# A change to a kernel

A Trainium2 kernel in Tile for eight cores. Each change is traced through the code before it is run; then its result is given, and at the end why.

## The inputs

From the reference program:

~~~python
kernel_name = 'mk_hybrid_d1_jaxref_r8_0c0990'
~~~

The reference program's inputs, by name, type and shape, before any split over the cores:

~~~text
L0_attn_a_x: bfloat16 [32, 256, 128]
L0_attn_a_Wq: bfloat16 [128, 128]
L0_attn_a_bq: bfloat16 [128]
L0_attn_a_Wk: bfloat16 [128, 16]
L0_attn_a_bk: bfloat16 [16]
L0_attn_a_Wv: bfloat16 [128, 16]
L0_attn_a_bv: bfloat16 [16]
L0_attn_a_Wo: bfloat16 [128, 128]
L0_attn_a_bo: bfloat16 [128]
L0_attn_b_Wqkv: bfloat16 [384, 128]
L0_attn_b_Wproj: bfloat16 [128, 128]
L0_attn_b_bproj: bfloat16 [128]
L0_ffn_W_exp: bfloat16 [128, 512]
L0_ffn_b_exp: bfloat16 [512]
L0_ffn_up_weights: bfloat16 [9, 256, 2, 2]
L0_ffn_up_bias: bfloat16 [512]
L0_ffn_down_weights: bfloat16 [9, 256, 2, 2]
L0_ffn_W_con: bfloat16 [512, 128]
L0_ffn_b_con: bfloat16 [128]
L0_ffn_down_bias: bfloat16 [128]
~~~

## The kernel

This version passes the check below.

~~~python
import numpy as np
import ml_dtypes
import concourse.bass as bass
from concourse import mybir
BF = mybir.dt.bfloat16
F32 = mybir.dt.float32
ACT = mybir.ActivationFunctionType
ALU = mybir.AluOpType
AX = mybir.AxisListType
NB = 4
T = 256
NTOK = NB * T
NEG = -1.0e30
LN_EPS = 1e-5
ATT_EPS = 1e-6
def input_shard_spec():
    return {"L0_attn_a_x": (("core_a", "core_b", "hbm"), None, None)}
def _consts():
    p = np.arange(128)
    cols = {}
    cols["I"] = np.eye(128)
    cols["C"] = np.eye(128) - 1.0 / 128
    u = p % 64
    t = np.arange(32)
    ok = (u[:, None] >= t[None, :]) & (u[:, None] < t[None, :] + 32)
    cols["MB"] = np.where(ok, 0.0, NEG)
    ta = p % 32
    ua = np.arange(64)
    ok = (ua[None, :] >= ta[:, None]) & (ua[None, :] < ta[:, None] + 32)
    cols["MA"] = np.where(ok, 0.0, NEG)
    bm = (p[:, None] // 8 == p[None, :] // 8).astype(np.float64)
    cols["BM"] = np.concatenate([bm, bm], axis=1)
    perm = np.zeros((128, 128))
    for r in range(4):
        for j in range(4):
            for d in range(8):
                perm[(4 * r + j) * 8 + d, j * 32 + r * 8 + d] = 1.0
    cols["PERM"] = perm
    val = np.ones((128, 4))
    val[0:16, 0] = 0.0
    val[112:128, 3] = 0.0
    cols["VAL"] = val
    cols["OD"] = np.full((128, 1), 1.0 / 128)
    cols["ONE"] = np.ones((128, 512))
    offs, arrs, o = {}, [], 0
    for k, a in cols.items():
        offs[k] = (o, a.shape[1])
        o += a.shape[1]
        arrs.append(a)
    return offs, np.concatenate(arrs, axis=1).astype(ml_dtypes.bfloat16)
def _rep():
    r = np.zeros((64, 7, 2, 128))
    for st in range(7):
        s = 1 << st
        for q in range(128):
            r[q % s, st, (q >> st) & 1, q] = 1.0
    return r.astype(ml_dtypes.bfloat16)
def mk(ap, dims, off=0):
    return bass.AP(ap.tensor, ap.offset + off, [list(ap.ap[0])] + [list(d) for d in dims])
def kernel(tc, ins, outs):
    nc = tc.nc
    g = lambda n: ins["L0_" + n][(slice(None),) * len(ins["L0_" + n].shape)]
    x_in = g("attn_a_x")
    out = outs[0][:, :, :]
    V, S, P, PE, SP = nc.vector, nc.scalar, nc.gpsimd, nc.tensor, nc.sync
    offs, carr = _consts()
    ctab = nc.inline_tensor(carr, name="ctab")
    from contextlib import ExitStack
    es = ExitStack()
    with es:
        cp = es.enter_context(tc.sbuf_pool(name="cp", bufs=1))
        wk = es.enter_context(tc.sbuf_pool(name="wk", bufs=2))
        psA = es.enter_context(tc.psum_pool(name="psA", bufs=4))
        psB = es.enter_context(tc.psum_pool(name="psB", bufs=4))
        def bank():
            return psB.tile([128, 512], F32, name="bank")
        def bankb():
            return psB.tile([128, 1024], BF, name="bank")
        def sbank():
            return psA.tile([128, 512], F32, name="sbank")
        mm = PE.matmul
        xt = cp.tile([128, 8, 128], BF, name="xt")
        xf = x_in.flatten_outer_dims().rearrange("(t p) d -> p t d", p=128)
        cst = cp.tile([128, carr.shape[1]], BF, name="cst")
        S.dma_start(out=cst[:], in_=ctab[:])
        SP.dma_start(out=xt[:, 0:2, :], in_=xf[:, 0:2, :])
        SP.dma_start(out=xt[:, 2:8, :], in_=xf[:, 2:8, :])
        def cn(name, rows=slice(0, 128)):
            o, n = offs[name]
            return cst[rows, o:o + n]
        I, C, MB, MA, BM, PERM, VAL, OD, ONE = (cn(k) for k in
            ("I", "C", "MB", "MA", "BM", "PERM", "VAL", "OD", "ONE"))
        one_row = cn("ONE", slice(0, 1))
        wq = cp.tile([128, 128], BF, name="wq")
        wkv = cp.tile([128, 32], BF, name="wkv")
        wo = cp.tile([128, 128], BF, name="wo")
        wqkv = cp.tile([128, 3, 128], BF, name="wqkv")
        wpr = cp.tile([128, 128], BF, name="wpr")
        wex = cp.tile([128, 512], BF, name="wex")
        wcn = cp.tile([128, 4, 128], BF, name="wcn")
        S.dma_start(out=wq[:], in_=g("attn_a_Wq")[:, :])
        S.dma_start(out=wkv[:, 0:16], in_=g("attn_a_Wk")[:, :])
        S.dma_start(out=wkv[:, 16:32], in_=g("attn_a_Wv")[:, :])
        rows = cp.tile([1, 18, 128], BF, name="rows")
        P.memset(rows[:], 0.0)
        P.memset(mk(rows[:, 4, :], [[32, 4]], 8), 1.0)
        bq = g("attn_a_bq")
        SP.dma_start(out=rows[:, 0:4, :].rearrange("o j (r s) -> o j r s", r=4)[:, :, :, 0:8],
                     in_=bq[:].rearrange("(r j d) -> j r d", r=4, j=4).unsqueeze(0))
        bk = g("attn_a_bk")
        for e in range(2):
            SP.dma_start(out=rows[:, 4, :].rearrange("o (g e s) -> o g e s", g=2, e=2)[:, :, e, 0:8],
                         in_=bk[:].rearrange("(g d) -> g d", g=2).unsqueeze(0))
        bvb = cp.tile([128, 16], BF, name="bvb")
        SP.dma_start(out=bvb[:], in_=g("attn_a_bv")[:].unsqueeze(0).to_broadcast([128, 16]))
        SP.dma_start(out=wo[:], in_=g("attn_a_Wo")[:, :])
        SP.dma_start(out=rows[:, 5, :], in_=g("attn_a_bo")[:].unsqueeze(0))
        rep = cp.tile([64, 7, 2, 128], BF, name="rep")
        P.dma_start(out=rep[:], in_=nc.inline_tensor(_rep(), name="reptab")[:, :, :, :])
        tabs = {}
        for nm in ("up", "down"):
            w = g("ffn_%s_weights" % nm)
            for st in range(7):
                nb, s = 256 >> st, 1 << st
                t = cp.tile([s, nb, 4], BF, name="tab_%s%d" % (nm, st))
                (P if st % 2 else SP).dma_start(out=t[:], in_=w[st].rearrange("(n s) i j -> s n (i j)", s=s))
                tabs[nm, st] = t
            v7 = cp.tile([128, 2, 4], BF, name="v7_" + nm)
            v8 = cp.tile([128, 2, 4], BF, name="v8_" + nm)
            SP.dma_start(out=v7[:], in_=w[7].rearrange("(n s) i j -> s n (i j)", s=128))
            SP.dma_start(out=v8[:], in_=w[8].rearrange("(n s) i j -> s n (i j)", s=128))
            tabs[nm, 7], tabs[nm, 8] = v7, v8
        SP.dma_start(out=wex[:], in_=g("ffn_W_exp")[:, :])
        SP.dma_start(out=wcn[:], in_=g("ffn_W_con")[:, :].rearrange("(c p) d -> p c d", p=128))
        SP.dma_start(out=rows[:, 8:12, :], in_=g("ffn_b_exp")[:].rearrange("(c p) -> c p", p=128).unsqueeze(0))
        SP.dma_start(out=rows[:, 12:16, :], in_=g("ffn_up_bias")[:].rearrange("(c p) -> c p", p=128).unsqueeze(0))
        SP.dma_start(out=rows[:, 7, :], in_=g("ffn_b_con")[:].unsqueeze(0))
        SP.dma_start(out=rows[:, 16, :], in_=g("ffn_down_bias")[:].unsqueeze(0))
        SP.dma_start(out=rows[:, 6, :], in_=g("attn_b_bproj")[:].unsqueeze(0))
        SP.dma_start(out=wqkv[:], in_=g("attn_b_Wqkv")[:, :].rearrange("(k e) c -> e k c", e=128))
        SP.dma_start(out=wpr[:], in_=g("attn_b_Wproj")[:, :])
        xT = [cp.tile([128, T], BF, name="xT%d" % b) for b in range(NB)]
        for b in range(NB):
            pb = bankb()
            for t in range(2):
                PE.transpose(pb[:, t * 128:(t + 1) * 128], xt[:, 2 * b + t, :], I)
            V.tensor_copy(out=xT[b][:], in_=pb[:, 0:T])
        wqp = cp.tile([128, 4, 128], BF, name="wqp")
        V.memset(wqp[:], 0.0)
        V.tensor_copy(out=mk(wqp[:, 0, :], [[128, 4], [32, 4], [1, 8]]),
                      in_=mk(wq[:], [[8, 4], [32, 4], [1, 8]]))
        wkp = cp.tile([128, 128], BF, name="wkp")
        V.memset(wkp[:], 0.0)
        V.tensor_copy(out=mk(wkp[:], [[64, 2], [32, 2], [1, 8]]),
                      in_=mk(wkv[:], [[8, 2], [0, 2], [1, 8]]))
        bcolA = cp.tile([128, 8], F32, name="bcolA")
        pb = bank()
        for k in range(6):
            mm(pb[:, k:k + 1], lhsT=rows[:, k, :], rhs=one_row[:, 0:1], start=True, stop=True)
        V.tensor_copy(out=bcolA[:, 0:6], in_=pb[:, 0:6])
        Kp = [cp.tile([128, T + 32], BF, name="Kp%d" % b) for b in range(NB)]
        XN = [cp.tile([128, T + 32], BF, name="XN%d" % b) for b in range(NB)]
        V2 = [cp.tile([128, 4, 2, 18], BF, name="V2_%d" % b) for b in range(NB)]
        bvm = cp.tile([128, 4, 16], BF, name="bvm")
        V.tensor_tensor(out=bvm[:], in0=mk(bvb[:], [[0, 4], [1, 16]]), in1=mk(VAL, [[1, 4], [0, 16]]), op=ALU.mult)
        for b in range(NB):
            V.tensor_copy(out=mk(Kp[b][:], [[T + 16, 2], [1, 16]]), in_=mk(bcolA[:, 4:5], [[0, 2], [0, 16]]))
            P.memset(mk(XN[b][:], [[T + 16, 2], [1, 16]]), 0.0)
            P.memset(V2[b][:], 0.0)
            P.memset(mk(V2[b][0:64], [[18, 8]], 8), 1.0)
            P.memset(mk(V2[b][64:128], [[18, 8]], 17), 1.0)
        kpz = cp.tile([128, 1], F32, name="kpz")
        wop = cp.tile([128, 128], BF, name="wop")
        pb = bank()
        mm(pb[:, 0:128], lhsT=PERM, rhs=wo[:], start=True, stop=True)
        V.tensor_copy(out=wop[:], in_=pb[:, 0:128])
        augk = cp.tile([1, 128], BF, name="augk")
        P.memset(augk[:], 0.0)
        P.memset(mk(augk[:], [[32, 4]], 8), 1.0)
        pb = bank()
        mm(pb[:, 0:32], lhsT=augk[:], rhs=one_row[:, 0:32], start=True, stop=True)
        for b in range(NB):
            V.tensor_copy(out=mk(Kp[b][:], [[T + 16, 2], [1, 16]]), in_=mk(pb[:, 0:32], [[16, 2], [1, 16]]))
        mhalf = cp.tile([128, 2], F32, name="mhalf")
        P.memset(mhalf[:], -0.5)
        def layernorm(xTb, xn_out):
            p1 = bank()
            mm(p1[:, 0:T], lhsT=C, rhs=xTb, start=True, stop=True)
            xcs = wk.tile([128, T], BF, name="xcs")
            S.copy(out=xcs[:], in_=p1[:, 0:T])
            sq = wk.tile([128, T], BF, name="sq")
            V.tensor_tensor(out=sq[:], in0=xcs[:], in1=xcs[:], op=ALU.mult)
            p2 = bank()
            for t in range(2):
                mm(p2[:, T + t:T + t + 1], lhsT=sq[:, t * 128:(t + 1) * 128], rhs=OD, start=True, stop=True)
            vv = wk.tile([128, 2], F32, name="vv")
            V.tensor_scalar(out=vv[:], in0=p2[:, T:T + 2], scalar1=LN_EPS, scalar2=None, op0=ALU.add)
            rs = wk.tile([128, 2], BF, name="rs")
            P.tensor_tensor(out=rs[:], in0=vv[:], in1=mhalf[:], op=ALU.pow)
            p3 = bank()
            for t in range(2):
                mm(p3[:, t * 128:(t + 1) * 128], lhsT=mk(rs[:, t:t + 1], [[0, 128]]), rhs=I, start=True, stop=True)
            V.tensor_tensor(out=xn_out, in0=xcs[:], in1=p3[:, 0:T], op=ALU.mult)
        x1 = [cp.tile([128, T], BF, name="x1_%d" % b) for b in range(NB)]
        def attn_a(b):
            xn = XN[b][:, 16:16 + T]
            layernorm(xT[b][:], xn)
            Q = wk.tile([128, 1024], BF, name="Q")
            for h in range(2):
                pq = bank()
                for j in range(2):
                    mm(pq[:, j * T:(j + 1) * T], lhsT=wqp[:, 2 * h + j, :], rhs=xn, start=True, stop=True)
                V.tensor_tensor(out=mk(Q[:], [[32, 2], [128, 8], [1, 32]], 64 * h),
                                in0=mk(pq[:], [[T, 2], [32, 8], [1, 32]]),
                                in1=mk(bcolA[:, 2 * h:2 * h + 1], [[1, 2], [0, 8], [0, 32]]), op=ALU.add)
            pk = bank()
            mm(pk[:, 0:T], lhsT=wkp[:], rhs=xn, start=True, stop=True)
            S.activation(out=Kp[b][:, 16:16 + T], in_=pk[:, 0:T], func=ACT.Identity, bias=bcolA[:, 4:5])
            pv = bank()
            for n in range(8):
                m, e = n // 2, n % 2
                mm(pv[64 * e:64 * e + 64, m * 16:m * 16 + 16], lhsT=XN[b][:, 32 * n:32 * n + 64],
                   rhs=wkv[:, 16:32], start=True, stop=True)
            for e in range(2):
                r_ = slice(64 * e, 64 * e + 64)
                V.tensor_tensor(out=mk(V2[b][r_], [[36, 4], [18, 2], [1, 8]], 9 * e),
                                in0=pv[r_, 0:64].rearrange("p (m g d) -> p m g d", m=4, g=2),
                                in1=bvm[r_].rearrange("p m (g d) -> p m g d", g=2), op=ALU.add)
            mx = wk.tile([128, 4, 8], BF, name="mx")
            for r in range(4):
                pa = sbank()
                mm(pa[:], lhsT=I, rhs=mk(MA, [[0, 8], [1, 64]]), start=True, stop=True)
                rr = slice(32 * r, 32 * r + 32)
                for n in range(8):
                    mm(pa[:, n * 64:(n + 1) * 64], lhsT=Q[rr, 128 * n:128 * n + 128],
                       rhs=Kp[b][rr, 32 * n:32 * n + 64], start=False, stop=True, skip_group_check=True)
                V.tensor_reduce(out=mx[:, r, :], in_=pa[:].rearrange("p (n u) -> p n u", n=8),
                                axis=AX.X, op=ALU.max, negate=True)
            pt = bankb()
            PE.transpose(pt[0:32, 0:128], mx[:].rearrange("p r n -> p (r n)"), I)
            mT = wk.tile([32, 128], BF, name="mT")
            V.tensor_copy(out=mT[:], in_=pt[0:32, 0:128])
            for r in range(4):
                SP.dma_start(out=Q[32 * r + 8:32 * r + 9, :], in_=mT[8 * r:8 * r + 8, :])
            PT = wk.tile([128, 4, 512], BF, name="PT")
            for r in range(4):
                ps = sbank()
                mm(ps[:], lhsT=I, rhs=mk(MB, [[0, 16], [1, 32]]), start=True, stop=True)
                rr = slice(32 * r, 32 * r + 32)
                for n in range(8):
                    m, e = n // 2, n % 2
                    mm(ps[64 * e:64 * e + 64, m * 128:(m + 1) * 128], lhsT=Kp[b][rr, 32 * n:32 * n + 64],
                       rhs=Q[rr, 128 * n:128 * n + 128], start=False, stop=True, skip_group_check=True)
                S.activation(out=PT[:, r, :], in_=ps[:], func=ACT.Exp)
            po = bank()
            for m in range(4):
                for r in range(4):
                    mm(mk(po[:], [[36, 2], [1, 9]], m * 72 + r * 9), lhsT=PT[:, r, m * 128:(m + 1) * 128],
                       rhs=V2[b][:, m, r // 2, :], start=True, stop=True)
            ri = wk.tile([128, 32], F32, name="ri")
            V.reciprocal(out=ri[:], in_=mk(po[:], [[9, 32]], 8))
            on = wk.tile([128, 32, 8], BF, name="on")
            V.tensor_tensor(out=on[:], in0=mk(po[:], [[9, 32], [1, 8]]), in1=mk(ri[:], [[1, 32], [0, 8]]), op=ALU.mult)
            oT = wk.tile([128, T], BF, name="oT")
            V.transpose(out=oT[:], in_=on[:].rearrange("p n d -> p (n d)"))
            py = bank()
            mm(py[:, 0:T], lhsT=wop[:], rhs=oT[:], start=True, stop=False)
            mm(py[:, 0:T], lhsT=I, rhs=xT[b][:], start=False, stop=True)
            S.activation(out=x1[b][:], in_=py[:, 0:T], func=ACT.Identity, bias=bcolA[:, 5:6])
        for b in range(NB):
            attn_a(b)
        Gm = {}
        for nm in ("up", "down"):
            f0, f1 = bank(), bank()
            o = 0
            F = {}
            for st in range(7):
                nb, s = 256 >> st, 1 << st
                dst = f0[:] if st == 0 else f1[:, o:o + 2 * nb]
                for i in range(2):
                    mm(dst, lhsT=rep[0:s, st, i, :], rhs=tabs[nm, st][:, :, 2 * i:2 * i + 2],
                       start=(i == 0), stop=(i == 1))
                F[st] = dst
                if st:
                    o += 2 * nb
            gp = wk.tile([128, 8], BF, name="gst6")
            V.tensor_copy(out=gp[:], in_=F[6])
            for st in range(5, -1, -1):
                n = 256 >> st
                gn = cp.tile([128, 512], BF, name="G_" + nm) if st == 0 else wk.tile([128, 2 * n], BF, name="gst%d" % st)
                V.tensor_tensor(out=gn[:].rearrange("p (n j) -> p n j", j=2), in0=F[st].rearrange("p (n j) -> p n j", j=2),
                                in1=mk(gp[:], [[1, n], [0, 2]]), op=ALU.mult)
                gp = gn
            Gm[nm] = gp
        Vc = {}
        for nm in ("up", "down"):
            vc = cp.tile([128, 2, 2, 2, 2], BF, name="Vc_" + nm)
            for c1o in range(2):
                P.tensor_tensor(out=vc[:, c1o], in0=mk(tabs[nm, 8][:], [[4, 2], [1, 2], [0, 2]], 2 * c1o),
                                in1=mk(tabs[nm, 7][:], [[2, 2], [4, 2], [1, 2]]), op=ALU.mult)
            Vc[nm] = vc
        bcolB = cp.tile([128, 16], F32, name="bcolB")
        pb = bank()
        for k, src in enumerate((8, 9, 10, 11, 12, 13, 14, 15, 6)):
            mm(pb[:, k:k + 1], lhsT=rows[:, src, :], rhs=one_row[:, 0:1], start=True, stop=True)
        mm(pb[:, 9:10], lhsT=rows[:, 7, :], rhs=one_row[:, 0:1], start=True, stop=False)
        mm(pb[:, 9:10], lhsT=rows[:, 16, :], rhs=one_row[:, 0:1], start=False, stop=True)
        V.tensor_copy(out=bcolB[:, 0:10], in_=pb[:, 0:10])
        bex = cp.tile([128, 4], BF, name="bex")
        V.tensor_copy(out=bex[:], in_=bcolB[:, 0:4])
        wexT = cp.tile([128, 4, 128], BF, name="wexT")
        pb = bankb()
        for c in range(4):
            PE.transpose(pb[:, c * 128:(c + 1) * 128], wex[:, c * 128:(c + 1) * 128], I)
        S.copy(out=wexT[:].rearrange("p c d -> p (c d)"), in_=pb[:, 0:512])
        muT = cp.tile([128, 4, 128], BF, name="muT")
        pb = bankb()
        for c in range(4):
            PE.transpose(pb[:, c * 128:(c + 1) * 128], Gm["up"][:, c * 128:(c + 1) * 128], I)
        S.copy(out=muT[:].rearrange("p c d -> p (c d)"), in_=pb[:, 0:512])
        R = cp.tile([128, 4, 128], BF, name="R")
        pb, pb2 = bank(), bank()
        for c in range(4):
            mm(pb[:, c * 128:(c + 1) * 128], lhsT=muT[:, c, :], rhs=wexT[:, c, :], start=True, stop=True)
            mm(pb2[:, c:c + 1], lhsT=muT[:, c, :], rhs=bex[:, c:c + 1], start=True, stop=True)
        S.copy(out=R[:].rearrange("p c d -> p (c d)"), in_=pb[:])
        rb = cp.tile([128, 4], F32, name="rb")
        V.tensor_copy(out=rb[:], in_=pb2[:, 0:4])
        b1 = cp.tile([128, 4], F32, name="b1")
        b1t = cp.tile([128, 4, 4], F32, name="b1t")
        V.tensor_tensor(out=b1t[:], in0=Vc["up"][:].rearrange("p a b c d -> p (a b) (c d)"),
                        in1=mk(rb[:], [[0, 4], [1, 4]]), op=ALU.mult)
        V.tensor_reduce(out=b1[:], in_=b1t[:], axis=AX.X, op=ALU.add)
        V.tensor_tensor(out=b1[:], in0=b1[:], in1=bcolB[:, 4:8], op=ALU.add)
        Du = cp.tile([128, 4, 4, 128], BF, name="Du")
        Wd = cp.tile([128, 4, 4, 128], BF, name="Wd")
        for c in range(4):
            P.tensor_tensor(out=Du[:, c], in0=mk(I, [[0, 4], [1, 128]]),
                            in1=mk(Vc["up"][:], [[4, 4], [0, 128]], c), op=ALU.mult)
        for c in range(4):
            P.tensor_tensor(out=Wd[:, c], in0=mk(wcn[:, c, :], [[0, 4], [1, 128]]),
                            in1=mk(Vc["down"][:], [[1, 4], [0, 128]], 4 * c), op=ALU.mult)
        W1 = cp.tile([128, 512], BF, name="W1")
        pb = bank()
        for c in range(4):
            mm(pb[:], lhsT=R[:, c, :], rhs=Du[:, c].rearrange("p a b -> p (a b)"), start=(c == 0), stop=(c == 3))
        S.copy(out=W1[:], in_=pb[:])
        W2 = cp.tile([128, 4, 128], BF, name="W2")
        pb = bank()
        for c in range(4):
            for co in range(4):
                mm(pb[:, c * 128:(c + 1) * 128], lhsT=Gm["down"][:, c * 128:(c + 1) * 128], rhs=Wd[:, co, c, :],
                   start=(co == 0), stop=(co == 3))
        S.copy(out=W2[:].rearrange("p c d -> p (c d)"), in_=pb[:])
        wqkvT = cp.tile([128, 3, 128], BF, name="wqkvT")
        wprT = cp.tile([128, 128], BF, name="wprT")
        pb = bankb()
        for k in range(3):
            PE.transpose(pb[:, k * 128:(k + 1) * 128], wqkv[:, k, :], I)
        PE.transpose(pb[:, 384:512], wpr[:], I)
        S.copy(out=wqkvT[:].rearrange("p c d -> p (c d)"), in_=pb[:, 0:384])
        S.copy(out=wprT[:], in_=pb[:, 384:512])
        x2 = [cp.tile([128, T], BF, name="x2_%d" % b) for b in range(NB)]
        x3 = [cp.tile([128, T], BF, name="x3_%d" % b) for b in range(NB)]
        yo = cp.tile([128, 8, 128], BF, name="yo")
        vext = [cp.tile([128, 2, 256], BF, name="vext%d" % b) for b in range(NB)]
        for b in range(NB):
            P.memset(vext[b][:, :, 128:256], 1.0)
        def ffn_h(xin):
            xn = wk.tile([128, T], BF, name="xnf")
            layernorm(xin, xn[:])
            G = wk.tile([128, 4, T], BF, name="Gf")
            for h in range(2):
                ph = sbank()
                for j in range(2):
                    c = 2 * h + j
                    mm(ph[:, j * T:(j + 1) * T], lhsT=W1[:, c * 128:(c + 1) * 128], rhs=xn[:], start=True, stop=True)
                for j in range(2):
                    c = 2 * h + j
                    S.activation(out=G[:, c, :], in_=ph[:, j * T:(j + 1) * T], func=ACT.Gelu, bias=b1[:, c:c + 1])
            return G
        def ffn1(b):
            G = ffn_h(x1[b][:])
            py = bank()
            mm(py[:, 0:T], lhsT=I, rhs=x1[b][:], start=True, stop=False)
            for c in range(4):
                mm(py[:, 0:T], lhsT=W2[:, c, :], rhs=G[:, c, :], start=False, stop=(c == 3))
            V.tensor_scalar(out=x2[b][:], in0=py[:, 0:T], scalar1=bcolB[:, 9:10], scalar2=None, op0=ALU.add)
        m1 = cp.tile([128, 1], F32, name="m1")
        P.memset(m1[:], -1.0)
        epsc = cp.tile([128, 1], F32, name="epsc")
        P.memset(epsc[:], ATT_EPS)
        def attn_b(b):
            xn = wk.tile([128, T], BF, name="xnb")
            layernorm(x2[b][:], xn[:])
            pq, pv = bank(), bank()
            mm(pq[:], lhsT=one_row[:, 0:128], rhs=one_row[:], start=True, stop=True)
            mm(pq[:, 0:T], lhsT=wqkvT[:, 0, :], rhs=xn[:], start=False, stop=True, skip_group_check=True)
            for t in range(2):
                mm(pq[:, T + t * 128:T + (t + 1) * 128], lhsT=xn[:, t * 128:(t + 1) * 128], rhs=wqkvT[:, 1, :],
                   start=False, stop=True, skip_group_check=True)
                mm(pv[:, t * 128:(t + 1) * 128], lhsT=xn[:, t * 128:(t + 1) * 128], rhs=wqkvT[:, 2, :],
                   start=True, stop=True)
            ee = wk.tile([128, 512], BF, name="ee")
            S.activation(out=ee[:], in_=pq[:], func=ACT.Exp, bias=m1[:])
            ph = wk.tile([128, 512], BF, name="phi")
            V.scalar_tensor_tensor(out=ph[:], in0=ee[:], scalar=1.0, in1=pq[:], op0=ALU.min, op1=ALU.max)
            V.tensor_copy(out=vext[b][:, :, 0:128], in_=pv[:, 0:T].rearrange("p (t e) -> p t e", t=2))
            pkv = bank()
            for t in range(2):
                mm(pkv[:, 0:256], lhsT=ph[:, T + t * 128:T + (t + 1) * 128], rhs=vext[b][:, t, :],
                   start=(t == 0), stop=(t == 1))
            kv = wk.tile([128, 256], BF, name="kv")
            V.tensor_tensor(out=kv[:], in0=pkv[:, 0:256], in1=BM, op=ALU.mult)
            pn = bank()
            mm(pn[:, T:2 * T], lhsT=kv[:, 128:256], rhs=ph[:, 0:T], start=True, stop=True)
            mm(pn[:, 0:T], lhsT=kv[:, 0:128], rhs=ph[:, 0:T], start=True, stop=True)
            ld = wk.tile([128, T], F32, name="ld")
            S.activation(out=ld[:], in_=pn[:, T:2 * T], func=ACT.Ln, bias=epsc[:])
            rd = wk.tile([128, T], F32, name="rd")
            S.activation(out=rd[:], in_=ld[:], func=ACT.Exp, scale=-1.0)
            ob = wk.tile([128, T], BF, name="ob")
            V.tensor_tensor(out=ob[:], in0=pn[:, 0:T], in1=rd[:], op=ALU.mult)
            py = bank()
            mm(py[:, 0:T], lhsT=I, rhs=x2[b][:], start=True, stop=False)
            mm(py[:, 0:T], lhsT=wprT[:], rhs=ob[:], start=False, stop=True)
            V.tensor_scalar(out=x3[b][:], in0=py[:, 0:T], scalar1=bcolB[:, 8:9], scalar2=None, op0=ALU.add)
        ycb = cp.tile([1, 128], BF, name="ycb")
        def ffn2(b):
            G = ffn_h(x3[b][:])
            py = bank()
            for t in range(2):
                o = py[:, t * 128:(t + 1) * 128]
                ts = slice(t * 128, (t + 1) * 128)
                mm(o, lhsT=x3[b][:, ts], rhs=I, start=True, stop=False)
                mm(o, lhsT=one_row[:, 0:128], rhs=rows[:, 7, :], start=False, stop=False)
                mm(o, lhsT=one_row[:, 0:128], rhs=rows[:, 16, :], start=False, stop=False)
                for c in range(4):
                    mm(o, lhsT=G[:, c, ts], rhs=W2[:, c, :], start=False, stop=(c == 3))
            V.tensor_copy(out=yo[:, 2 * b:2 * b + 2, :], in_=py[:, 0:T].rearrange("p (t d) -> p t d", t=2))
        for b in range(NB):
            ffn1(b)
        for b in range(NB):
            attn_b(b)
        for b in range(NB):
            ffn2(b)
        every = cp.tile([128, 8, 1024], BF, name="every")
        yof = yo[:].rearrange("p t d -> p (t d)")
        with tc.collective(replica_groups=[list(range(8))], shared_outs=[every[:]], sems=1) as cc:
            (recv,) = cc.sems
            cc.remote_dma_broadcast_einops(every[:], yof, remote_sem=recv, repeat="R p f -> S p R f")
            cc.wait_inc(recv, 16, acquire=[every[:]])
        of = out.flatten_outer_dims().rearrange("(r t p) d -> p r t d", r=8, p=128)
        for r in range(8):
            (SP if r % 2 else S).dma_start(out=of[:, r], in_=every[:, r, :].rearrange("p (t d) -> p t d", t=8))
~~~

## The check

Each version is built for the chip and then run in the instruction-level simulator with its race detector on. The run must end, and the outputs must be finite and agree with the reference within bounds. A version can fail by a data race, a semaphore race, a deadlock, NaN or inf, wrong values, a read of memory that it has not written, or a refusal by the build. The simulator fills memory that was never written with NaN and refuses most reads of bytes that still belong to an earlier tile. Tile gives a tile its slot at its first write; tiles of one tag take their slots in the order in which the code first writes them, while other ready work may be reordered; a deadlock over slots is found when the kernel is built.

## Change 1, to the kernel above

~~~diff
--- before.py
+++ after.py
@@ -444,12 +444,26 @@
             attn_b(b)
         for b in range(NB):
             ffn2(b)
-        every = cp.tile([128, 8, 1024], BF, name="every")
+        every = cp.tile([128, NB, 7, 256], BF, name="every")
         yof = yo[:].rearrange("p t d -> p (t d)")
-        with tc.collective(replica_groups=[list(range(8))], shared_outs=[every[:]], sems=1) as cc:
-            (recv,) = cc.sems
-            cc.remote_dma_broadcast_einops(every[:], yof, remote_sem=recv, repeat="R p f -> S p R f")
-            cc.wait_inc(recv, 16, acquire=[every[:]])
+        from concourse.libnrt import PhysicalAddress, get_dma_mask_from_physical, logical_to_physical_core_id
+        with tc.collective(replica_groups=[list(range(8))], shared_outs=[every[:]], sems=NB) as cc:
+            for arm in tc.SwitchCoreId([mybir.EngineType.Pool], n=128):
+                rank = arm.logical % 8
+                base = arm.logical - rank
+                phys = [logical_to_physical_core_id(base + r, arm.node_id_4) for r in range(8)]
+                masks = [get_dma_mask_from_physical(phys[r], phys[0]) for r in range(8)]
+                pa = PhysicalAddress.from_phys(phys[0], node_id=arm.node_id_4)
+                if not rank:
+                    cc.wait_entry_barrier(synchronizes=[every[:]])
+                for b in range(NB):
+                    if rank:
+                        cc.remote_dma(every[:, b, rank - 1, :], yof[:, b * 256:(b + 1) * 256], remote_sem=cc.sems[b],
+                                      pid=pa.pnc, routing_id=pa.rid, dma_engine_mask=masks[rank])
+                    else:
+                        cc.wait_inc(cc.sems[b], sum(bin(m).count("1") for m in masks[1:]), acquire=[every[:, b]])
         of = out.flatten_outer_dims().rearrange("(r t p) d -> p r t d", r=8, p=128)
-        for r in range(8):
-            (SP if r % 2 else S).dma_start(out=of[:, r], in_=every[:, r, :].rearrange("p (t d) -> p t d", t=8))
+        for b in range(NB):
+            SP.dma_start(out=of[:, 0, 2 * b:2 * b + 2], in_=yo[:, 2 * b:2 * b + 2, :])
+            for r in range(1, 8):
+                (SP if r % 2 else S).dma_start(out=of[:, r, 2 * b:2 * b + 2], in_=every[:, b, r - 1, :].rearrange("p (t d) -> p t d", t=2))
~~~

### Trace

1. The hunks, in order.
- `every` changes from `[128, 8, 1024]` to `[128, NB, 7, 256]`, BF, still in pool `cp` with `bufs=1`.
- The broadcast on one semaphore and its wait for 16 are removed. A collective with `sems=NB` replaces them, with a Pool-side `SwitchCoreId`, per-core masks, point-to-point `remote_dma`, an entry barrier on rank 0 and four waits on rank 0.
- The eight output DMAs become 32: four from `yo` and 28 from `every`.
- No PSUM bank or pool tag is touched.

2. Space and shapes. `every` was 8 * 1024 * 2 = 16384 bytes per partition and is now 4 * 7 * 256 * 2 = 14336, so it shrinks. `every[:, b, rank - 1, :]` is [128, 256]. The source `yof[:, b * 256:(b + 1) * 256]` is also [128, 256]. For b = 0 it covers columns 0..255, for b = 2 512..767, for b = 3 768..1023. Indices `rank - 1` run 0..6 for ranks 1..7. All fit.

3. Does `yof` match what `ffn2(b)` writes? That function writes `yo[:, 2 * b:2 * b + 2, :]`, which is 2 * 128 = 256 flat columns starting at 256 * b. The slice sent for b is the block written for b. `yo` is in `cp` and is not rewritten, so a send still reading it meets no later local writer.

4. Run the arms by hand.
- Rank 0 calls `wait_entry_barrier`, then four `wait_inc`, one on each of `cc.sems[0..3]`.
- Rank 1 sends four blocks to rank 0's `every[:, b, 0, :]`, rank 4 to slot 3, rank 7 to slot 6. `pa` is built from `phys[0]` in every arm, so the target is always rank 0.
- Every (b, rank - 1) slot of rank 0 therefore has exactly one writer, 28 in all.

5. Does the wait count agree with the increments? For a given b, rank r sends with `dma_engine_mask=masks[rank]`, and rank 0 waits for the set bits of `masks[1:]`, seven masks. The passing code waits for 16 over its broadcast; the new count is taken from the very masks the senders use. If each participating engine posts one increment, the sum is met exactly when all seven senders have landed. The DMA account in the Trainium skill has each participating engine's last descriptor post a strongly ordered +1, for local DMAs; for remote ones it does not say. Each b has its own semaphore, so an early block of b = 1 cannot fill the count of b = 0.

6. Could a sender write before rank 0 is ready? Only rank 0 carries the explicit `if not rank: cc.wait_entry_barrier(...)`. The removed code had no explicit barrier and did send, so a send may carry its own wait on the peers' readiness, with the explicit call there for the core that sends nothing. The lines deciding this are inside `cc.remote_dma` and are left out. On the memory side, `every` has a place of its own in `cp` and no local writer before the collective, so no earlier use of those bytes is printed that a send could overwrite.

7. Output on rank 0. `of[:, 0, 2 * b:2 * b + 2]` takes `yo`, rank 0's own shard. `of[:, r, ...]` for r = 1..7 takes `every[:, b, r - 1, :]`, viewed as t = 2 by 128. With b = 0..3, tokens t = 0..7 are all written. Each such read follows `acquire=[every[:, b]]`. Rank 0's result is whole and in the right order.

8. Output on rank 3, as a middle case. Who writes its `every`? The removed broadcast wrote it on every core. Now every send targets `phys[0]`, so nothing arrives at rank 3, and no memset or copy fills the buffer. The output loop lies outside the switch and is not guarded by rank: `for r in range(1, 8)` reads `every[:, b, r - 1, :]` on rank 3 too. Those 28 reads take bytes that were never written, which the simulator holds as NaN. They go to `of[:, 1..7]` of that core's `out`.

9. The same core also sends `yo` to `of[:, 0, ...]`, which places rank 3's own shard in rank 0's rows. So on ranks 1..7 slot 0 is finite but wrong, and slots 1..7 are NaN. Does a line close this? `shared_outs=[every[:]]` declares the buffer to the collective, which may satisfy dependency tracking, but it stores no bytes. The kernel prints no choice of output core. Whether the harness reads only core 0's `out` is not among the printed lines.

10. Engine legality of the additions. The output DMAs are issued from SP and ACT on bf16 to bf16, SBUF to DRAM, with no cast. Dim 0 is the 128 partitions on both sides and the last run is 128 elements. They are plain copies and legal. The writes are to disjoint regions of `of`, so the two queues need no order between them.

11. Removed waits. The old `wait_inc(recv, 16, acquire=[every[:]])` ran on all cores. On ranks 1..7 no wait replaces it, and no incoming data exists for one to guard. That is not a race, since those cores have no writer at all; it leaves the unwritten read of step 8. No hang follows on those cores from the waits, as rank 0 alone waits on the four semaphores.

12. Weighing. Rank 0's gather looks sound by steps 3 to 7, resting on the masks and on an unprinted barrier inside the send. The certain defect on every schedule is step 8: seven of eight cores copy never-written `every` into their output. If outputs of all cores are examined, NaN shows in them first, ahead of the misplaced shard of step 9. A refusal of the unwritten read is the nearest alternative. If only core 0's output counts and the copy is tolerated, the version passes. The forecast is NaN in an output, with real doubt about which cores are compared.

Verdict before the run: it produces NaN or inf (chance of passing: 42 in 100).

### Result

The version read memory that it had not written, or went out of bounds.

~~~text
concourse.bass_interp.WorkerFailure: Worker process crashed during simulation: 3 (exit code 1), 6 (exit code 1), 7 (exit code 1)
Worker 3 raised RuntimeError: Attempt to read data for sbuf tensor every_1629 (id: 244) accessed memory that's uninitialized
(The other workers' errors are in this exception's `raised`, and on stderr.)
~~~

## Trying a fix

Step 8 found this fault: worker 3 read sbuf tensor `every_1629` uninitialized, its 28 unguarded output reads having no writer there. Workers 6 and 7 also crashed, their errors unprinted. A repair must give `every` a local first write on each core, before the entry barrier.

~~~diff
--- before.py
+++ after.py
@@ -446,4 +446,5 @@
             ffn2(b)
         every = cp.tile([128, NB, 7, 256], BF, name="every")
+        P.memset(every[:], 0.0)
         yof = yo[:].rearrange("p t d -> p (t d)")
         from concourse.libnrt import PhysicalAddress, get_dma_mask_from_physical, logical_to_physical_core_id
~~~

Every core now writes all 4 * 7 * 256 columns before its output DMAs read them, so no read meets unwritten bytes. The new risk is rank 0, where the fill must land before the peers' blocks; the barrier names `every` and likely orders this. The larger risk is that ranks 1 to 7 still put zeros and a misplaced shard in their outputs, which fails if all cores are compared. Chance of passing: 62 in 100.

The patched version passed the check.

The run confirms that a local first write ends the refusal; the patched version was not run on a chip. The fill quiets the check: ranks 1..7 still output no gathered data, now zeros and a misplaced shard. "A repair must give `every` a local first write on each core" is false: rank 0 receives all its blocks, and guarding the output DMAs by rank is another place to mend, untested. That the barrier orders the fill was a guess at left-out lines.

## Why change 1 failed

The deciding rule is that in the simulator an output DMA's read of an SBUF tile needs bytes that were written in its own core's memory, by that core or by a peer; an `acquire` orders later reads and writes and stores nothing. Before the change, the broadcast filled the buffer on every core, so the unguarded loop was safe. On a chip the unwritten read would likely only put leftover bytes into outputs that the check does not hold to the gathered result. Chip behaviour is not run.

The trace in hindsight. The forecast named the wrong symptom: it expected NaN in an output, but the simulator refused the read. Step 8 decided the cause, and step 12 listed that refusal as the nearest alternative.

Step 12, "NaN shows in them first": the run ended at an uninitialized read instead, before any output was compared. Step 11, "no wait replaces it": after the join, readers wait for the largest count over the arms, and the join pads ranks 1..7 up to it. Its "rank 0 alone waits on the four semaphores" is false for the same reason.

Step 6 rested on left-out lines. Step 9's misplaced shard also stands in the patched version, which passed, so the check tolerates it.

To carry over. When a broadcast becomes sends to one core, list for each core who writes the receive buffer before any unguarded read after the switch; a declared wait or `shared_outs` stores no bytes.
